# A change to a kernel

A Trainium2 kernel in raw Bass. Each change is traced through the code before it is run; then its result is given, and at the end why.

## The inputs

From the reference program:

~~~python
kernel_name = 'mk_flamingo_gated_d2_seqx_r8_1c8099'
~~~

The reference program's inputs, by name, type and shape:

~~~text
x: float32 [8, 128, 128]
ctx_1024: float32 [8, 128, 128]
mask_BxS2_bf0: bool [8, 128]
g_xattn: float32 [2]
g_ffn: float32 [2]
L0_xattn_Wq: float32 [128, 1024]
L0_xattn_Wk: float32 [128, 1024]
L0_xattn_Wv: float32 [128, 1024]
L0_xattn_Wo: float32 [1024, 128]
L0_xattn_bo: float32 [128]
L0_ffn_gate_w: float32 [12, 128]
L0_ffn_expert_bias: float32 [12]
L0_ffn_w1: float32 [8, 256, 128]
L0_ffn_w2: float32 [8, 128, 256]
L1_xattn_Wq: float32 [128, 128]
L1_xattn_bq: float32 [128]
L1_xattn_Wk: float32 [128, 128]
L1_xattn_bk: float32 [128]
L1_xattn_Wv: float32 [128, 128]
L1_xattn_bv: float32 [128]
L1_xattn_Wo: float32 [128, 128]
L1_xattn_bo: float32 [128]
L1_ffn_router_w: float32 [128, 8]
L1_ffn_router_b: float32 [8]
L1_ffn_routed_w1: float32 [8, 128, 64]
L1_ffn_routed_w3: float32 [8, 128, 64]
L1_ffn_routed_w2: float32 [8, 64, 128]
L1_ffn_shared_w1: float32 [2, 128, 64]
L1_ffn_shared_w3: float32 [2, 128, 64]
L1_ffn_shared_w2: float32 [2, 64, 128]
~~~

## The kernel

This version passes the check below. Parts that the changes do not touch are left out, as marked.

~~~python
import math
from contextlib import ExitStack
import concourse.bass as bass
from concourse import mybir
F32 = mybir.dt.float32
F32R = mybir.dt.float32r
BF16 = mybir.dt.bfloat16
U8 = mybir.dt.uint8
ALU = mybir.AluOpType
ACT = mybir.ActivationFunctionType
X = mybir.AxisListType.X
P = 128
B = 8
T = B * P
HALF = T // 2
HB = B // 2
H4 = 4
G = 4
DH0 = 64
SCALE0 = DH0 ** -0.5
DH1 = 8
SCALE1 = DH1 ** -0.5
GR = H4 * DH1
# ... lines 24 to 28 left out
MASKED = -float(2 ** 100)
EPS = 1e-5
N0 = 6
N1 = 2
def build(nc, x, ctxT, mask, g_x, g_f, w0, wo0, bo0, gw0, gb0, f0w1, f0w2,
          wqk1, bqk1, wv1, bv1, wo1, bo1, gw1, gb1, f1w13, f1w2,
          ident, causal, head_row, rev0, rev1, out):
    with ExitStack() as ctx:
        def sb(name, shape, dt=F32):
            return ctx.enter_context(nc.sbuf_tensor(name, shape, dt))
        def sem(name):
            return ctx.enter_context(nc.semaphore(name))
# ... lines 41 to 108 left out
        gate_dram = nc.dram_tensor("gate_dram", (4, E0, HALF), F32, kind="Internal").ap()
        bank = [ctx.enter_context(nc.psum_tensor(f"bank{i}", [P, 512], F32)) for i in range(8)]
        S_BANK, T_BANK, M_BANK, O_BANK, L_BANK = bank[0:2], bank[2:4], bank[4:6], bank[6], bank[7]
        def heads(b):
            return b[:, :].rearrange("p (h k) -> p h k", h=H4)
        def half(h):
            return slice(HALF * h, HALF * (h + 1))
        def seqs(h):
            return slice(HB * h, HB * (h + 1))
        def part_of_weights(n, part):
            if part == "v":
                return slice(512, 768), at[0]["wv_split"]
            return slice(0, 512 if n == 0 else 256), at[n]["w_split"]
        TILES1 = 2 * G * HB
        K_LO, Q_LO = slice(GR, 2 * GR), slice(2 * GR, 4 * GR)
        def by_seq(ap):
            return ap[:].rearrange("p (b k) -> p b k", b=HB)
        def bank1(r, j):
            return O_BANK if r < 2 else M_BANK[j]
        def pair1(u):
            return u if u < C1 else (u - 1) % C1
        def added(u):
            return u - u // E0F
        in_x, in_ctx, in_w, in_mask, in_misc, in_f0, in_w1, in_f1 = (
            sem(n) for n in ("in_x", "in_ctx", "in_w", "in_mask", "in_misc", "in_f0", "in_w1", "in_f1"))
        consts, ctx_hi, ctx_split, mask_done, tanh_done = (
            sem(n) for n in ("consts", "ctx_hi", "ctx_split", "mask_done", "tanh_done"))
        order = {e: [sem(f"{e}_order"), 0] for e in ("dve", "pool")}
        def link(eng, name, ins):
            c = order[name]
            c[1] += 1
            ins.then_inc(c[0], 1)
            eng.wait_ge(c[0], c[1])
        def named(prefix, names):
            return {n: sem(f"{prefix}_{n}") for n in names.split()}
# ... lines 144 to 154 left out
        def _(sp):
            def spread(dst, src, n, s):
                sp.dma_start(dst, src.rearrange("(a t) -> a t", a=1).to_broadcast([P, n])).then_inc(s, 16)
# ... lines 158 to 173 left out
            def row(src, i):
                return src[i] if isinstance(i, int) else src[bass.ds(i, 1)].rearrange("a p n -> (a p) n")
            def attention_weights(n, w_src, width, wo_src, wo_dst, b_src=None):
                a = at[n]
                def step(s, i, ahead):
                    if ahead is not None:
                        sp.wait_ge(a["w_split"], 2 * s + 2)
                        if n == 0:
                            sp.wait_ge(a["wv_split"], 2 * s + 2)
                        sp.dma_start(w_raw[:, 0:width], row(w_src, ahead)).then_inc(a["w_in"], 16)
                        if b_src is not None:
                            sp.wait_ge(a["b_split"], s + 1)
                            sp.dma_start(b_raw[:], row(b_src, ahead)).then_inc(a["b_in"], 16)
                    if not (isinstance(s, int) and s == 0):
                        sp.wait_ge(a["y_p"], s)
                    sp.dma_start(wo_dst, row(wo_src, i)).then_inc(a["wo_in"], 16)
                step(0, 0, 1)
                with sp.Fori(1, G - 1) as i:
                    step(i, i, i + 1)
                step(G - 1, G - 1, 0)
                with sp.Fori(0, G - 1) as i:
                    step(i + G, i, i + 1)
                step(2 * G - 1, G - 1, None)
            def expert_weights(n, w_src, w2_src):
                f, steps, width = ex[n], w_src.shape[0], w2_src.shape[2]
# ... lines 199 to 206 left out
            def group_weights1(r):
                a = at[1]
                if r:
                    sp.wait_ge(a["w_split"], 2 * r)
                sp.dma_start(w_raw[:, 0:256], wqk1[r % G]).then_inc(a["w_in"], 16)
                if r:
                    sp.wait_ge(a["b_split"], r)
                sp.dma_start(b_raw[:], bqk1[r % G]).then_inc(a["b_in"], 16)
# ... lines 215 to 234 left out
                sp.dma_start(out.rearrange("b t d -> t b d")[:, seqs(h), :], xn[:, seqs(h), :]).then_inc(stored, 16)
            sp.wait_ge(stored, 32)
        @block.gpsimd
        def _(pool):
            g = nc.gpsimd
            def constants(values):
                for dst, value in values:
                    g.memset(dst, value).then_inc(consts, 1)
            def split_experts(n, piece):
                f, w = ex[n], (E0F if n == 0 else C1) * 2 * P // 4
                sl = slice(w * piece, w * (piece + 1))
                pool.wait_ge(f["w_hi"], piece + 1)
                g.tensor_tensor(ew_lo[:, sl], ew_raw[:, sl], ew_hi[:, sl].bitcast(F32), ALU.subtract
                                ).then_inc(f["w_lo"], 1)
            def split_lo(n, s, part):
                sl, done = part_of_weights(n, part)
                pool.wait_ge(done, 2 * s + 1)
                g.tensor_tensor(w_lo[:, sl], w_raw[:, sl], w_hi[:, sl].bitcast(F32), ALU.subtract
                                ).then_inc(done, 1)
            def norm(n, h):
                s = ln[n]
                pool.wait_ge(s["stat"], h + 1)
                if n == h == 0:
                    pool.wait_ge(consts, 3)
                link(pool, "pool", g.tensor_scalar(var_eps[:, seqs(h)], mv[:, seqs(h), 1], EPS, None, ALU.add))
                g.tensor_tensor(rstd[:, seqs(h)], var_eps[:, seqs(h)], neg_half[:, seqs(h)], ALU.pow
                                ).then_inc(s["rstd"], 1)
            def best_difference(n, h):
                pool.wait_ge(ex[n]["diff"], h + 1)
                g.tensor_tensor(rs[:, 3, :], euler[:], rs[:, 2, :], ALU.pow).then_inc(ex[n]["ediff"], 1)
            def zero_experts(h):
                pool.wait_ge(ex[0]["gate"], 2 * h + 2)
                g.tensor_tensor(xz[:, seqs(h), :], xn[:, seqs(h), :],
                                wzero[:, seqs(h)].unsqueeze(2).to_broadcast([P, HB, P]), ALU.mult
                                ).then_inc(ln[2]["xz"], 1)
            def normalise(a, s, t, flat=False):
                pool.wait_ge(a["rsum"], HB * s + t + 1)
                if t >= 2 or flat and s:
                    pool.wait_ge(a["probsT_p"], HB * s + t - 1)
                g.tensor_tensor(probs_n[:, t % 2], probs[:, t % 2],
                                rsum[:, t % 2, :].unsqueeze(2).to_broadcast([P, H4, P]), ALU.mult
                                ).then_inc(a["probs_n"], 1)
            def main0(s, ahead, layer=None, diff=False):
                for t in range(HB):
                    normalise(at[0], s, t)
                    if t == 1 and ahead:
                        split_lo(0, s + 1, "kq")
                    if t == 2 and layer:
                        norm(*layer)
                    if t == 2 and diff:
                        best_difference(0, 0)
                    if t == 2 and ahead:
                        split_lo(0, s + 1, "v")
            def attention0(layers):
                for h in range(2):
                    main0(G * h, True, layers[h])
                    split_experts(0, 2 * h)
                    main0(G * h + 1, True, diff=h)
                    split_experts(0, 2 * h + 1)
                    if h:
                        zero_experts(0)
                    with pool.Fori(G * h + 2, G * h + G - h) as s:
                        main0(s, True)
                main0(2 * G - 1, False)
            def keys1(r):
                a = at[1]
                pool.wait_ge(a["k_hi"], r + 1)
                g.tensor_tensor(k1f[:, r % 2], k1f[:, r % 2], by_seq(k1hi).bitcast(F32), ALU.subtract
                                ).then_inc(a["k_s"], 1)
            def queries1(r):
                a = at[1]
                pool.wait_ge(a["q_hi"], r + 1)
                if r > 1:
                    pool.wait_ge(a["scores"], HB * (r - 1))
                g.tensor_tensor(by_seq(q1s[:, r % 2]), q1f, by_seq(q1hi).bitcast(F32), ALU.subtract
                                ).then_inc(a["q_ready"], 1)
            def slots1(hooks):
                for q in range(-1, TILES1):
                    s, t = divmod(q, HB)
                    if q + 1 < TILES1:
                        normalise(at[1], (q + 1) // HB, (q + 1) % HB, flat=True)
                    if q >= 0:
                        if t == 2 and s + 2 < 2 * G:
                            keys1(s + 2)
                        if t == 2 and s + 3 < 2 * G:
                            split_lo(1, s + 3, "kq")
                        if t == 3 and s + 2 < 2 * G:
                            queries1(s + 2)
                    for hook in hooks.get((s, t), ()):
                        hook()
            def expert(n, u):
                f = ex[n]
                if n == 0 and u % E0F:
                    pool.wait_ge(f["y_g"], u + 1)
                    h, e = divmod(u, E0F)
                    if e > 1:
                        pool.wait_ge(f["acc"], added(u - 1))
                    g.tensor_tensor(accT[:, half(h)], accT[:, half(h)], y_g[:, u % 2, :], ALU.add
                                    ).then_inc(f["acc"], 1)
            def experts(n, hooks):
                for u in range(2 * (E0F if n == 0 else C1)):
                    expert(n, u)
                    if u in hooks:
                        hooks[u]()
            constants(((neg_half[:], -0.5), (euler[:], math.e), (kpad[:], 0.0)))
            norm(0, 0)
            split_lo(0, 0, "kq")
            constants(((vpad[:], 0.0), (k1hi[:].bitcast(F32), 0.0), (q1hi[:].bitcast(F32), 0.0), (oT1[:], 0.0),
                       (wo1_st[:], 0.0), (bscale[:, 0:1], SCALE1), (bscale[:, 1:2], 1.0)))
            split_lo(0, 0, "v")
            attention0(((0, 1), (1, 0)))
            pool.wait_ge(at[0]["scores"], 2 * G * HB)
            g.memset(v1pad, 0.0).then_inc(at[1]["v_zero"], 1)
            split_lo(1, 0, "kq")
            experts(0, {0: lambda: norm(1, 1), 4: lambda: best_difference(0, 1), 6: lambda: zero_experts(1),
                        E0F: lambda: norm(2, 0), E0F + 1: lambda: keys1(0), E0F + 4: lambda: split_lo(1, 1, "kq"),
                        E0F + 5: lambda: queries1(0), E0F + 6: lambda: keys1(1),
                        E0F + 7: lambda: (split_lo(1, 2, "kq"), queries1(1))})
            slots1({(0, 2): [lambda: norm(2, 1)], (0, 1): [lambda: split_experts(1, 0)],
                    (1, 2): [lambda: split_experts(1, 1)], (2, 2): [lambda: split_experts(1, 2)],
                    (3, 2): [lambda: split_experts(1, 3)], (4, 2): [lambda: norm(3, 0)], (5, 3): [lambda: best_difference(1, 0)]})
            norm(3, 1)
            experts(1, {1: lambda: best_difference(1, 1)})
        @block.scalar
        def _(act):
            sc = nc.scalar
            def split_experts(n, piece):
                f, w = ex[n], (E0F if n == 0 else C1) * 2 * P // 4
                sl = slice(w * piece, w * (piece + 1))
                act.wait_ge(f["w_in"], 16)
                if n and piece == 0:
                    act.wait_ge(ex[0]["h_p"], 4 * E0F)
                sc.activation(ew_hi[:, sl], ew_raw[:, sl], ACT.Copy).then_inc(f["w_hi"], 1)
            def split_hi(n, s, part, used):
                sl, done = part_of_weights(n, part)
                if used is not None:
                    act.wait_ge(*used)
                act.wait_ge(at[n]["w_in"], 16 * s + 16)
                sc.activation(w_hi[:, sl], w_raw[:, sl], ACT.Copy).then_inc(done, 1)
            def xnT_hi_copy(n, h):
                act.wait_ge(ln[n]["xnT_p"], h + 1)
                sc.activation(xnT_hi[:, half(h)], L_BANK[:], ACT.Copy).then_inc(ln[n]["xnT_hi"], 1)
            def softmax(a, s, t, flat=False):
                act.wait_ge(a["nmax"], HB * s + t + 1)
                if t >= 2 or flat and s:
                    act.wait_ge(a["probs_n"], HB * s + t - 1)
                for h in range(H4):
                    sc.activation(probs[:, t % 2, h, :], heads(S_BANK[t % 2])[:, h, :], ACT.Exp,
                                  bias=nmax[:, t % 2, h:h + 1], accum_out=sums[:, t % 2, h:h + 1]
                                  ).then_inc(a["exp"], 1)
            def queries0(s, p):
                a = at[0]
                act.wait_ge(a["proj"], N0 * s + 2 * p + 2)
                sc.activation(qT[:, p, :], M_BANK[1][:], ACT.Copy, scale=SCALE0).then_inc(a["q_ready"], 1)
            def values0(s, j):
                a = at[0]
                act.wait_ge(a["proj"], N0 * s + 5 + j)
                dst = vpad[:, 2 * j:2 * j + 2].rearrange("p b (c h) d -> p (b c) (h d)", h=2)
                src = M_BANK[j][:].rearrange("p (m d) -> p m d", m=4)
                for hh in range(2):
                    sc.activation(dst[:, :, 192 * hh:192 * hh + DH0], src[:, :, DH0 * hh:DH0 * (hh + 1)], ACT.Copy
                                  ).then_inc(a["v_ready"], 1)
            def keys1(r):
                a = at[1]
                act.wait_ge(a["k_p"], r + 1)
                if r == 0:
                    act.wait_ge(at[0]["o_p"], 2 * G * HB)
                elif r > 1:
                    act.wait_ge(a["k_ready"], H4 * (r - 1))
                act.wait_ge(a["b_split"], r + 1)
                sc.activation(k1f[:, r % 2], bank1(r, 0)[:].rearrange("p (b k) -> p b k", b=HB), ACT.Identity,
                              bias=bqk[:, 1:2]).then_inc(a["k_free"], 1)
            def queries1(r):
                a = at[1]
                act.wait_ge(a["q_p"], r + 1)
                if r:
                    act.wait_ge(a["q_ready"], r)
                sc.activation(q1f, bank1(r, 1)[:].rearrange("p (b k) -> p b k", b=HB), ACT.Identity,
                              bias=bqk[:, 0:1], scale=SCALE1).then_inc(a["q_free"], 1)
            def probsT1(s):
                a = at[1]
                act.wait_ge(a["probsT_p"], HB * s + 3)
                act.wait_ge(a["o_p"], HB * s + 1)
                sc.activation(probsT[:, 0], heads(T_BANK[0]), ACT.Copy).then_inc(a["probsT_a"], 1)
            def slots1(hooks):
                for q in range(-1, TILES1):
# ... lines 421 to 432 left out
                    for hook in hooks.get((s, t), ()):
                        hook()
            def main0(s, ahead):
                a = at[0]
                for t in range(HB):
                    softmax(a, s, t)
                    if t < 2:
                        values0(s, t)
                    if t == 1 and ahead:
                        split_hi(0, s + 1, "kq", (a["proj"], N0 * s + 4))
                    if t == 2 and ahead:
                        split_hi(0, s + 1, "v", (a["proj"], N0 * s + 6))
            def gates_out(n, h):
                f, rows = ex[n], E0 if n == 0 else E1S
                act.wait_ge(f["gateT_p"], h + 1)
                if h or n:
                    prev, k = (ex[n], 16 * h) if h else (ex[0], 32)
                    act.wait_ge(prev["gate_out"], k)
                sc.activation(gateT[0:rows, :], L_BANK[0:rows, :], ACT.Copy).then_inc(f["gateT"], 1)
                act.wait_ge(f["gateT"], h + 1)
                act.dma_start(gate_dram[2 * n + h, 0:rows, :], gateT[0:rows, :]).then_inc(f["gate_out"], 16)
# ... lines 454 to 469 left out
            def attention0():
                for h in range(2):
                    for p in range(2):
                        queries0(G * h, p)
                    main0(G * h, True)
                    split_experts(0, 2 * h)
                    queries0(G * h + 1, 0)
                    xnT_hi_copy(h, 1 - h)
                    queries0(G * h + 1, 1)
                    main0(G * h + 1, True)
                    split_experts(0, 2 * h + 1)
                    if h == 0:
                        with act.Fori(2, G) as s:
                            for p in range(2):
                                queries0(s, p)
                            main0(s, True)
                for s in (G + 2, G + 3):
                    queries0(s, 0)
                    queries0(s, 1)
                    main0(s, s < 2 * G - 1)
                    if s == G + 2:
                        gates_out(0, 0)
                gates_in_(0, 0)
            def expert(n, u):
                f = ex[n]
                for c in range(C0 if n == 0 else 1):
                    act.wait_ge(f["h_p"], 2 * u + c + 1)
                    if u >= 2:
                        act.wait_ge(f["y_p"], u - 1)
                    sc.activation(hid[:, u % 2, c, :], bank[2 * (u % 2) + c][:], ACT.Silu).then_inc(f["hid"], 1)
            def experts(n, hooks):
                steps = E0F if n == 0 else C1
                for u in range(2 * steps):
                    expert(n, u)
                    for hook in hooks.get(u, ()):
                        hook()
            def split_ctx(h):
                act.wait_ge(in_ctx, 16 * h + 16)
                sc.activation(ctxT_hi[:, half(h)], ctx_f[:, half(h)], ACT.Copy).then_inc(ctx_hi, 1)
            split_ctx(0)
            split_hi(0, 0, "kq", None)
            xnT_hi_copy(0, 0)
            split_hi(0, 0, "v", None)
            act.wait_ge(in_misc, 80)
            sc.activation(tanh_g[:], gates_in[:], ACT.Tanh).then_inc(tanh_done, 1)
# ... lines 515 to 532 left out
        def _(dve):
            v = nc.vector
            def residual_stats(n, h):
                s = ln[n]
                if n > 0:
                    dve.wait_ge(s["accT_t"], h + 1)
                    p_out = L_BANK[:].rearrange("p (b d) -> p b d", b=HB)
                    if n == 1 and h == 0:
                        dve.wait_ge(tanh_done, 1)
                    if n == 2:
                        dve.wait_ge(s["xz"], h + 1)
                        link(dve, "dve", v.tensor_tensor(xz[:, seqs(h), :], xz[:, seqs(h), :], p_out, ALU.add))
                        p_out = xz[:, seqs(h), :]
                    g = {1: 0, 2: 2, 3: 1}[n]
                    link(dve, "dve", v.scalar_tensor_tensor(
                        x_sb[:, seqs(h), :], p_out, tanh_g[:, g:g + 1], x_sb[:, seqs(h), :], ALU.mult, ALU.add))
                for b in range(HB * h, HB * (h + 1)):
                    ins = v.bn_stats(stats[:, b, :], x_sb[:, b, :])
                link(dve, "dve", ins)
                for b in range(HB * h, HB * (h + 1)):
                    ins = v.bn_aggr(mv[:, b, :], stats[:, b, :])
                ins.then_inc(s["stat"], 1)
            def normed(n, h):
                dve.wait_ge(ln[n]["rstd"], h + 1)
                dve.wait_ge(ln[n]["stat"], h + 1)
                for b in range(HB * h, HB * (h + 1)):
                    v.tensor_scalar(xn[:, b, :], x_sb[:, b, :], mv[:, b, 0:1], rstd[:, b:b + 1],
                                    ALU.subtract, ALU.mult).then_inc(ln[n]["xn"], 1)
            def xnT_lo_copy(n, h):
                s = ln[n]
                dve.wait_ge(s["xnT_hi"], h + 1)
                v.tensor_tensor(xnT_lo[:, half(h)], L_BANK[:], xnT_hi[:, half(h)].bitcast(F32), ALU.subtract
                                ).then_inc(s["xnT"], 1)
                if n % 2:
                    v.tensor_copy(xnT[:, half(h)], L_BANK[:]).then_inc(s["xnT"], 1)
            def route_best(n, h, parts=(0, 1)):
                f, ne = ex[n], E0 if n == 0 else E1
                t_ = lambda k: rt[:, k, :, 0:ne]
                wide = lambda ap: ap.unsqueeze(2).to_broadcast([P, HB, ne])
                over = lambda r: r[:].unsqueeze(1).to_broadcast([P, HB, ne])
                L = logit[:, :, 0:ne]
                def first_best(src, best, onehot):
                    link(dve, "dve", v.tensor_reduce(rs[:, best, :], src, X, ALU.max))
                    link(dve, "dve", v.tensor_tensor(t_(2), src, wide(rs[:, best, :]), ALU.is_equal))
                    link(dve, "dve", v.tensor_tensor(t_(2), t_(2), over(rev_sb[n]), ALU.mult))
                    link(dve, "dve", v.tensor_reduce(rs[:, 7, :], t_(2), X, ALU.max))
                    link(dve, "dve", v.tensor_tensor(t_(onehot), t_(2), wide(rs[:, 7, :]), ALU.is_equal))
                if 0 in parts:
                    dve.wait_ge(f["logit_p"], h + 1)
                    link(dve, "dve", v.tensor_tensor(
                        L, L_BANK[:, 0:HB * ne].rearrange("p (b e) -> p b e", e=ne), over(gb_sb[n]), ALU.add))
                    first_best(L, 0, 0)
                if 1 in parts:
                    link(dve, "dve", v.scalar_tensor_tensor(t_(3), t_(0), -3.0e38, L, ALU.mult, ALU.add))
                    first_best(t_(3), 1, 1)
                    v.tensor_tensor(rs[:, 2, :], rs[:, 1, :], rs[:, 0, :], ALU.subtract).then_inc(f["diff"], 1)
            def route_gates(n, h):
                f, ne = ex[n], E0 if n == 0 else E1
                t_ = lambda k: rt[:, k, :, 0:ne]
                wide = lambda ap: ap.unsqueeze(2).to_broadcast([P, HB, ne])
                dve.wait_ge(f["ediff"], h + 1)
                link(dve, "dve", v.tensor_scalar(rs[:, 4, :], rs[:, 3, :], 1.0, None, ALU.add))
                link(dve, "dve", v.reciprocal(rs[:, 5, :], rs[:, 4, :]))
                link(dve, "dve", v.tensor_tensor(rs[:, 6, :], rs[:, 5, :], rs[:, 3, :], ALU.mult))
                v.tensor_tensor(t_(4), t_(0), wide(rs[:, 5, :]), ALU.mult)
                link(dve, "dve", v.tensor_tensor(t_(5), t_(1), wide(rs[:, 6, :]), ALU.mult))
                if n == 1 and h == 0:
                    v.memset(gate[:, :, E1:E1S], 1.0)
                v.tensor_tensor(gate[:, :, 0:ne], t_(4), t_(5), ALU.add).then_inc(f["gate"], 1)
                if n == 0:
                    dve.wait_ge(f["gate"], 2 * h + 1)
                    v.tensor_reduce(wzero[:, seqs(h)], gate[:, :, E0F:E0], X, ALU.add).then_inc(f["gate"], 1)
            def tile_max(a, s, t):
                dve.wait_ge(a["scores"], HB * s + t + 1)
                v.tensor_reduce(nmax[:, t % 2, :], heads(S_BANK[t % 2]), X, ALU.max, negate=True
                                ).then_inc(a["nmax"], 1)
            def tile_rsum(a, s, t, flat=False):
                dve.wait_ge(a["exp"], H4 * (HB * s + t + 1))
                if t >= 2 or flat and s:
                    dve.wait_ge(a["probs_n"], HB * s + t - 1)
                v.reciprocal(rsum[:, t % 2, :], sums[:, t % 2, :]).then_inc(a["rsum"], 1)
            def tile_probsT(a, s, t):
                dve.wait_ge(a["probsT_p"], HB * s + t + 1)
                if t >= 2:
                    dve.wait_ge(a["o_p"], HB * s + t - 1)
                v.tensor_copy(probsT[:, t % 2], heads(T_BANK[t % 2])).then_inc(a["probsT"], 1)
            def tile_probsT1(s, t):
                a = at[1]
                dve.wait_ge(a["probsT_p"], HB * s + t + 1)
                if t >= 2 or s:
                    dve.wait_ge(a["o_p"], HB * s + t - 1)
                v.tensor_copy(probsT[:, t % 2], heads(T_BANK[t % 2])).then_inc(a["probsT"], 1)
            def tile_oT(n, s, t):
                a = at[n]
                if n and s and t == 0:
                    dve.wait_ge(a["y_p"], s)
                dve.wait_ge(a["o_p"], HB * s + t + 1)
                if n == 0:
                    v.tensor_copy(oT[:, :, P * t:P * (t + 1)], O_BANK[:, 0:2 * P].rearrange("p (a q) -> p a q", a=2)
                                  ).then_inc(a["oT"], 1)
                else:
                    v.tensor_copy(oT1[0:GR, P * t:P * (t + 1)], O_BANK[0:GR, 0:P]).then_inc(a["oT"], 1)
            def add_output(n, s, first, h):
                a = at[n]
                dve.wait_ge(a["y_p"], s + 1)
                if first:
                    v.tensor_scalar(accT[:, half(h)], M_BANK[0][:], col[:, n:n + 1], None, ALU.add).then_inc(a["acc"], 1)
                else:
                    dve.wait_ge(a["acc"], s)
                    v.tensor_tensor(accT[:, half(h)], M_BANK[0][:], accT[:, half(h)], ALU.add).then_inc(a["acc"], 1)
            def keys0(s, p):
                a = at[0]
                dve.wait_ge(a["proj"], N0 * s + 2 * p + 1)
                src = M_BANK[0][:].rearrange("p (b k) -> p b k", b=HB)
                for hh in range(2):
                    rows = slice(DH0 * hh, DH0 * (hh + 1))
                    v.tensor_copy(kpad[rows, p, :, hh, :], src[rows]).then_inc(a["k_ready"], 1)
            def tail_and_keys0(s, tail):
                a = at[0]
                if tail:
                    tile_rsum(a, s - 1, 3)
                keys0(s, 0)
                if tail:
                    tile_probsT(a, s - 1, 2)
                    tile_oT(0, s - 1, 1)
                keys0(s, 1)
                if tail:
                    tile_probsT(a, s - 1, 3)
                    tile_oT(0, s - 1, 2)
                    tile_oT(0, s - 1, 3)
            def biases1(s):
                a = at[1]
                dve.wait_ge(a["b_in"], 16 * s + 16)
                if s:
                    dve.wait_ge(a["q_free"], s)
                v.tensor_tensor(bqk[:], b_raw[:], bscale[:], ALU.mult).then_inc(a["b_split"], 1)
            def values_all1(h):
                a = at[1]
                dve.wait_ge(a["v_p"], h + 1)
                dve.wait_ge(in_w1, 32)
                v.tensor_tensor(v1_sb, (M_BANK[1] if h else O_BANK)[:].rearrange("p (b d) -> p b d", b=HB),
                                bv1_sb[:].unsqueeze(1).to_broadcast([P, HB, P]), ALU.add).then_inc(a["v_sb"], 1)
            def values1(r):
                a = at[1]
                dve.wait_ge(a["v_sb"], r // G + 1)
                if r == 0:
                    dve.wait_ge(a["v_zero"], 1)
                if r > 1:
                    dve.wait_ge(a["o_p"], HB * (r - 1))
                for hd in range(H4):
                    c = GR * (r % G) + DH1 * hd
                    v.tensor_copy(v1pad[:, r % 2, :, hd, DH1 * hd:DH1 * (hd + 1)], v1_sb[:, :, c:c + DH1]
                                  ).then_inc(a["v_ready"], 1)
            def key_hi1(r):
                a = at[1]
                dve.wait_ge(a["k_free"], r + 1)
                if r:
                    dve.wait_ge(a["k_s"], r)
                v.tensor_copy(by_seq(k1hi)[K_LO], k1f[K_LO, r % 2]).then_inc(a["k_hi"], 1)
            def query_hi1(r):
                a = at[1]
                dve.wait_ge(a["q_free"], r + 1)
                if r:
                    dve.wait_ge(a["q_ready"], r)
                v.tensor_copy(by_seq(q1hi)[Q_LO], q1f[Q_LO]).then_inc(a["q_hi"], 1)
            def spread_keys1(r, head_pair):
                a = at[1]
                dve.wait_ge(a["k_s"], r + 1)
                if r > 1:
                    dve.wait_ge(a["scores"], HB * (r - 1))
                for hd in head_pair:
                    v.tensor_scalar(k1pad[:, r % 2, :, hd, :], k1f[:, r % 2], col[:, 2 + hd:3 + hd], None, ALU.mult
                                    ).then_inc(a["k_ready"], 1)
            def slots1(hooks):
                a = at[1]
                for q in range(-2, TILES1 + 1):
                    s, t = divmod(q, HB)
                    if q + 2 < TILES1:
                        tile_max(a, (q + 2) // HB, (q + 2) % HB)
                    if 0 <= q + 1 < TILES1:
                        tile_rsum(a, (q + 1) // HB, (q + 1) % HB, True)
                    if 0 <= q < TILES1 and t != 2:
                        tile_probsT1(s, t)
                    if q >= 0 and t == 2 and s:
                        add_output(1, s - 1, (s - 1) % G == 0, (s - 1) // G)
                    if q >= 1:
                        tile_oT(1, (q - 1) // HB, (q - 1) % HB)
                    if q >= 0:
                        ahead = s + 2 < 2 * G
                        if t == 0 and 2 <= s + 1 < 2 * G:
                            spread_keys1(s + 1, (2, 3))
                        if t == 1 and ahead:
                            key_hi1(s + 2)
                        if t == 1 and 2 <= s + 1 < 2 * G:
                            values1(s + 1)
                        if t == 2 and ahead:
                            query_hi1(s + 2)
                        if t == 3 and ahead:
                            spread_keys1(s + 2, (0, 1))
                        if t == 3 and s + 3 < 2 * G:
                            biases1(s + 3)
                        if t == 3 and s == G - 2:
                            values_all1(1)
                    for hook in hooks.get((s, t), ()):
                        hook()
                add_output(1, 2 * G - 1, False, 1)
            def main0(s, other, first, after_max2=None, after_rsum1=None, after_rsum2=None, end=None):
                a = at[0]
                tile_max(a, s, 0)
                tile_max(a, s, 1)
                tile_rsum(a, s, 0)
                tile_max(a, s, 2)
                if after_max2:
                    after_max2()
                if other is not None:
                    add_output(0, s - 1, first, other)
                tile_rsum(a, s, 1)
                if after_rsum1:
                    after_rsum1()
                tile_probsT(a, s, 0)
                tile_max(a, s, 3)
                tile_rsum(a, s, 2)
                if after_rsum2:
                    after_rsum2()
                tile_probsT(a, s, 1)
                tile_oT(0, s, 0)
                if end:
                    end()
            def attention0():
                tail_and_keys0(0, False)
                split_ctx(1)
                make_mask(1)
                main0(0, None, False, after_rsum2=lambda: residual_stats(0, 1), end=lambda: normed(0, 1))
                tail_and_keys0(1, True)
                xnT_lo_copy(0, 1)
                main0(1, 0, True)
                with dve.Fori(2, G) as s:
                    tail_and_keys0(s, True)
                    main0(s, 0, False)
                tail_and_keys0(G, True)
                main0(G, 0, False, after_rsum2=lambda: residual_stats(1, 0), end=lambda: normed(1, 0))
                tail_and_keys0(G + 1, True)
                xnT_lo_copy(1, 0)
                main0(G + 1, 1, True, after_max2=lambda: route_best(0, 0, (0,)),
                      after_rsum1=lambda: route_best(0, 0, (1,)))
                tail_and_keys0(G + 2, True)
                main0(G + 2, 1, False, after_max2=lambda: route_gates(0, 0))
                tail_and_keys0(G + 3, True)
                main0(G + 3, 1, False)
                s, a = 2 * G - 1, at[0]
                tile_rsum(a, s, 3)
                tile_probsT(a, s, 2)
                tile_oT(0, s, 1)
                tile_probsT(a, s, 3)
                tile_oT(0, s, 2)
                tile_oT(0, s, 3)
                add_output(0, s, False, 1)
            def expert0(u):
                f, h, e = ex[0], u // E0F, u % E0F
                if e % 2 == 0:
                    dve.wait_ge(gates_back[e // 2], 16 * (h + 1))
                dve.wait_ge(f["y_p"], u + 1)
                if e == 0:
                    v.tensor_tensor(accT[:, half(h)], M_BANK[u % 2][:], gbc[h][:, e, :], ALU.mult).then_inc(f["y_g"], 1)
                else:
                    if u > 2:
                        dve.wait_ge(f["acc"], added(u - 2))
                    v.tensor_tensor(y_g[:, u % 2, :], M_BANK[u % 2][:], gbc[h][:, e, :], ALU.mult
                                    ).then_inc(f["y_g"], 1)
            def expert1_hidden(u):
                f, h, e, side = ex[1], u // C1, pair1(u), u % 2
                dve.wait_ge(f["hid"], u + 1)
                dve.wait_ge(f["h_p"], 2 * u + 2)
                up = v.tensor_tensor(hid[:, side, 1, :], hid[:, side, 0, :], bank[2 * side + 1][:], ALU.mult)
                if e == C1 - 1:
                    up.then_inc(f["up"], 2)
                else:
                    up.then_inc(f["up"], 1)
                    dve.wait_ge(gates_back[4], 32 * (h + 1))
                    dve.wait_ge(f["up"], 2 * u + 1)
                    v.tensor_tensor(hid[:, side, 1, :], hid[:, side, 1, :], gbc[h][:, e, :], ALU.mult
                                    ).then_inc(f["up"], 1)
            def expert1_output(u):
                f, h, e = ex[1], u // C1, u % C1
                dve.wait_ge(f["y_p"], u + 1)
                if e == 0:
                    v.tensor_copy(accT[:, half(h)], M_BANK[u % 2][:]).then_inc(f["acc"], 1)
                else:
                    dve.wait_ge(f["acc"], u)
                    v.tensor_tensor(accT[:, half(h)], M_BANK[u % 2][:], accT[:, half(h)], ALU.add
                                    ).then_inc(f["acc"], 1)
            def finish(h):
                dve.wait_ge(fin_t, h + 1)
                v.scalar_tensor_tensor(xn[:, seqs(h), :], L_BANK[:].rearrange("p (b d) -> p b d", b=HB),
                                       tanh_g[:, 3:4], x_sb[:, seqs(h), :], ALU.mult, ALU.add).then_inc(fin, 1)
            dve.wait_ge(in_x, 16)
            residual_stats(0, 0)
            def split_ctx(h):
                dve.wait_ge(ctx_hi, h + 1)
                v.tensor_tensor(ctxT_lo[:, half(h)], ctx_f[:, half(h)], ctxT_hi[:, half(h)].bitcast(F32), ALU.subtract
                                ).then_inc(ctx_split, 1)
            split_ctx(0)
            normed(0, 0)
            dve.wait_ge(in_w, 16)
            v.tensor_copy(id_bf[:], id_sb[:]).then_inc(mask_done, 1)
            xnT_lo_copy(0, 0)
            def make_mask(h):
                dve.wait_ge(in_mask, 32)
                v.scalar_tensor_tensor(maskb[:, seqs(h), :], by_seq(mask_u8[:, half(h)]), MASKED,
                                       causal_sb[:].unsqueeze(1).to_broadcast([P, HB, P]), ALU.mult, ALU.min
                                       ).then_inc(mask_done, 1)
# ... lines 844 to 847 left out
            attention0()
            hooks = {0: lambda: residual_stats(1, 1), 1: lambda: normed(1, 1), 3: lambda: xnT_lo_copy(1, 1),
                     4: lambda: route_best(0, 1), 5: lambda: route_gates(0, 1),
                     E0F - 1: lambda: biases1(0), E0F: lambda: residual_stats(2, 0),
                     E0F + 1: lambda: (normed(2, 0), key_hi1(0)),
                     E0F + 2: lambda: values_all1(0),
                     E0F + 3: lambda: (xnT_lo_copy(2, 0), spread_keys1(0, range(H4))),
# ... lines 855 to 863 left out
            dve.wait_ge(consts, 10)
            slots1({(0, 2): [lambda: residual_stats(2, 1)], (0, 3): [lambda: normed(2, 1)],
                    (1, 1): [lambda: xnT_lo_copy(2, 1)], (4, 2): [lambda: residual_stats(3, 0)],
                    (4, 3): [lambda: normed(3, 0)], (5, 1): [lambda: xnT_lo_copy(3, 0)],
                    (5, 3): [lambda: route_best(1, 0)], (6, 0): [lambda: route_gates(1, 0)]})
            hooks = {0: lambda: xnT_lo_copy(3, 1), 1: lambda: (route_best(1, 1), route_gates(1, 1)),
                     C1 + 1: lambda: finish(0)}
            residual_stats(3, 1)
            expert1_hidden(0)
            normed(3, 1)
            for u in range(2 * C1):
                if u + 1 < 2 * C1:
# ... lines 876 to 881 left out
        def _(pe):
            mm = nc.tensor.matmul
            def three(out_, w, m):
                mm(out_, w[0], m[0], start=True, stop=False)
                mm(out_, w[0], m[1], start=False, stop=False)
                return mm(out_, w[1], m[0], start=False, stop=True)
            def four_transposes(src):
                for b in range(HB):
                    ins = nc.tensor.transpose(L_BANK[:, P * b:P * (b + 1)], src(b), id_sb[:])
                return ins
            def acc_transposes(done, h):
                four_transposes(lambda b: accT[:, HALF * h + P * b:HALF * h + P * (b + 1)]).then_inc(done, 1)
            def xn_transposes(n, h):
                pe.wait_ge(ln[n]["xn"], HB * (h + 1))
                four_transposes(lambda b: xn[:, HB * h + b, :]).then_inc(ln[n]["xnT_p"], 1)
            def logits(n, h):
                ne = E0 if n == 0 else E1
                pe.wait_ge(ln[2 * n + 1]["xnT"], 2 * (h + 1))
                for b in range(HB):
                    o = HALF * h + P * b
                    ins = mm(L_BANK[:, ne * b:ne * (b + 1)], xnT[:, o:o + P], gw_sb[n][:], start=True, stop=True)
                ins.then_inc(ex[n]["logit_p"], 1)
            def gate_transposes(n, h):
                rows = E0 if n == 0 else E1S
                pe.wait_ge(ex[n]["gate"], (2 if n == 0 else 1) * (h + 1))
                for b in range(HB):
                    ins = nc.tensor.transpose(L_BANK[0:rows, P * b:P * (b + 1)], gate[:, b, 0:rows], id_sb[:])
                ins.then_inc(ex[n]["gateT_p"], 1)
# ... lines 910 to 937 left out
            def scores0(s, h, t):
# ... lines 939 to 947 left out
                mm(heads(sb_), id_bf[:], maskb[:, HB * h + t, :].unsqueeze(1).to_broadcast([P, H4, P]),
                   start=True, stop=False)
                for p in range(2):
                    ins = mm(sb_[:, 256 * p:256 * (p + 1)], qT[:, p, P * t:P * (t + 1)],
                             kpad[:, p, t, :, :].rearrange("p h k -> p (h k)"), start=False, stop=(p == 1))
                ins.then_inc(a["scores"], 1)
            def scores1(s, t):
# ... lines 955 to 963 left out
            def transposed1(q):
                s, t = divmod(q, HB)
                if t == 2:
                    pe.wait_ge(at[1]["probsT_a"], s + 1)
                else:
                    pe.wait_ge(at[1]["probsT"], (HB - 1) * s + min(t + 1, HB - 1))
# ... lines 970 to 998 left out
            def output(n, s, bank_read):
# ... lines 1000 to 1008 left out
                ins.then_inc(a["y_p"], 1)
            def junction0(s, h, tail, after_turn3=None):
                key_or_query0(s, h, 0, 0)
                if tail:
                    turn(0, s - 1, 2)
                key_or_query0(s, h, 0, 1)
                if tail:
                    values(0, s - 1, 1)
                key_or_query0(s, h, 1, 0)
                if tail:
                    turn(0, s - 1, 3)
                if after_turn3:
                    after_turn3()
                if tail:
                    values(0, s - 1, 2)
                key_or_query0(s, h, 1, 1)
                if tail:
                    values(0, s - 1, 3)
            def keys1(r):
                a = at[1]
                pe.wait_ge(a["w_split"], 2 * r + 2)
                if r == 0:
                    pe.wait_ge(at[0]["oT"], 2 * G * HB)
                elif r == 1:
                    pe.wait_ge(a["q_free"], 1)
                elif r == 2:
                    pe.wait_ge(ex[0]["y_g"], 2 * E0F)
                elif r == 3:
                    pe.wait_ge(a["k_free"], 3)
                else:
                    pe.wait_ge(a["acc"], r - 3)
                three(bank1(r, 0)[:], (w_hi[:, P:2 * P], w_lo[:, P:2 * P]),
                      [m[:, half(r // G)] for m in (ctxT_hi, ctxT_lo)]).then_inc(a["k_p"], 1)
# ... lines 1042 to 1066 left out
            def slots1(hooks):
                for q in range(-2, TILES1 + 1):
                    s, t = divmod(q, HB)
                    if q + 2 < TILES1:
                        scores1((q + 2) // HB, (q + 2) % HB)
                    if 0 <= q < TILES1:
                        turn(1, s, t)
                    if 0 <= q < TILES1:
                        if t == 2 and s == G - 2:
                            values_all1(1)
                        if t == 1 and s:
                            output(1, s - 1, (at[1]["k_free"], s + 3) if s + 2 < 2 * G else
                                   (at[1]["acc"], s - 1))
                    if q >= 1:
                        values(1, (q - 1) // HB, (q - 1) % HB)
                    if q >= 0 and t == 0 and s + 2 < 2 * G:
                        queries1(s + 2)
                    if q >= -1 and t == 3 and s + 3 < 2 * G:
                        keys1(s + 3)
                    for hook in hooks.get((s, t), ()):
                        hook()
                output(1, 2 * G - 1, (at[1]["acc"], 2 * G - 1))
            def main0(s, h, add, after_v=None, after_scores3=None, end=None):
                a = at[0]
                scores0(s, h, 0)
                project_values0(s, h, 0)
                scores0(s, h, 1)
                project_values0(s, h, 1)
                if after_v:
                    after_v()
                scores0(s, h, 2)
                if add:
                    output(0, s - 1, (a["v_ready"], 4 * s + 2))
                turn(0, s, 0)
                scores0(s, h, 3)
                if after_scores3:
                    after_scores3()
                turn(0, s, 1)
                values(0, s, 0)
                if end:
                    end()
            def attention0():
                junction0(0, 0, False)
                main0(0, 0, False)
                def second_half_in():
                    pe.wait_ge(ln[0]["xnT"], 1)
                    xn_transposes(0, 1)
                junction0(1, 0, True, second_half_in)
                main0(1, 0, True)
                with pe.Fori(2, G) as s:
                    junction0(s, 0, True)
                    main0(s, 0, True)
                def first_half_back():
                    pe.wait_ge(at[0]["acc"], G)
                    pe.wait_ge(ln[0]["xnT"], 2)
                    acc_transposes(ln[1]["accT_t"], 0)
                junction0(G, 1, True)
                main0(G, 1, True, after_scores3=first_half_back)
                junction0(G + 1, 1, True, lambda: xn_transposes(1, 0))
                main0(G + 1, 1, True, after_v=lambda: logits(0, 0))
                junction0(G + 2, 1, True)
                main0(G + 2, 1, True, after_scores3=lambda: gate_transposes(0, 0))
                junction0(G + 3, 1, True)
                main0(G + 3, 1, True)
                s = 2 * G - 1
                turn(0, s, 2)
                values(0, s, 1)
                turn(0, s, 3)
                values(0, s, 2)
                values(0, s, 3)
                output(0, s, (at[0]["v_ready"], 4 * s + 4))
            def expert_hidden(n, u):
                f, side, h = ex[n], u % 2, u // (E0F if n == 0 else C1)
                e = u % E0F if n == 0 else pair1(u)
                if u == 0:
                    pe.wait_ge(f["w_hi"], 4)
                    pe.wait_ge(f["w_lo"], 4)
                if u >= 2:
                    if n == 0:
                        pe.wait_ge(f["hid"], 2 * (u - 1))
                    else:
                        pe.wait_ge(f["up"], 2 * (u - 1))
                for c in range(2):
                    o = 2 * P * e + P * c
                    three(bank[2 * side + c][:], (ew_hi[:, o:o + P], ew_lo[:, o:o + P]),
                          [m[:, half(h)] for m in (xnT_hi, xnT_lo)]).then_inc(f["h_p"], 1)
            def expert_output(n, u):
                f, side, e = ex[n], u % 2, u % E0F if n == 0 else pair1(u)
                if u == 0:
                    pe.wait_ge(f["wo_in"], 16)
                if u >= 2:
                    pe.wait_ge(f["y_g"] if n == 0 else f["acc"], u - 1)
                elif u == 0:
                    pe.wait_ge(at[n]["acc"], 2 * G)
                if n == 0:
                    pe.wait_ge(f["hid"], 2 * (u + 1))
                    for c in range(C0):
                        ins = mm(M_BANK[side][:], ew2[:, e, c, :], hid[:, side, c, :],
                                 start=(c == 0), stop=(c == C0 - 1))
                else:
                    pe.wait_ge(f["up"], 2 * (u + 1))
                    ins = mm(M_BANK[side][:], ew2[:, e, 0, :], hid[:, side, 1, :], start=True, stop=True)
                ins.then_inc(f["y_p"], 1)
            def experts(n, hooks):
                steps = 2 * (E0F if n == 0 else C1)
                expert_hidden(n, 0)
                for u in range(steps):
                    if u in hooks:
                        hooks[u]()
                    if u + 1 < steps:
                        expert_hidden(n, u + 1)
                    expert_output(n, u)
            def sums_back(m, h, complete, bank_read):
                pe.wait_ge(*complete)
                pe.wait_ge(*bank_read)
                acc_transposes(ln[m]["accT_t"] if m < 4 else fin_t, h)
            pe.wait_ge(in_w, 16)
            xn_transposes(0, 0)
            attention0()
            experts(0, {
                0: lambda: sums_back(1, 1, (at[0]["acc"], 2 * G), (ex[0]["gateT"], 1)),
                3: lambda: xn_transposes(1, 1),
                5: lambda: logits(0, 1),
                7: lambda: gate_transposes(0, 1),
                E0F: lambda: keys1(0),
                E0F + 1: lambda: sums_back(2, 0, (ex[0]["acc"], added(E0F - 1)), (ex[0]["gateT"], 2)),
# ... lines 1193 to 1195 left out
            slots1({(0, 0): [lambda: sums_back(2, 1, (ex[0]["acc"], added(2 * E0F - 1)), (ln[2]["xnT"], 1))],
                    (1, 0): [lambda: xn_transposes(2, 1)],
                    (4, 2): [lambda: sums_back(3, 0, (at[1]["acc"], G), (ln[2]["xnT"], 2))],
                    (5, 0): [lambda: xn_transposes(3, 0)], (5, 2): [lambda: logits(1, 0)],
                    (6, 2): [lambda: gate_transposes(1, 0)]})
            sums_back(3, 1, (at[1]["acc"], 2 * G), (ex[1]["gateT"], 1))
            experts(1, {
                1: lambda: xn_transposes(3, 1),
                2: lambda: logits(1, 1),
                3: lambda: gate_transposes(1, 1),
                C1 + 1: lambda: sums_back(4, 0, (ex[1]["acc"], C1), (ex[1]["gateT"], 2))})
            sums_back(4, 1, (ex[1]["acc"], 2 * C1), (fin, 1))
def kernel(**inp):
    import numpy as np
    import concourse.bacc as bacc
    from concourse.bass_utils import run_bass_kernel_spmd as run
    a = {k: np.asarray(v) for k, v in inp.items()}
    t = np.ascontiguousarray
# ... lines 1214 to 1217 left out
    quad = np.arange(P) // GR
    head_row = ((np.arange(P)[:, None] % GR // DH1 == np.arange(H4)[None, :])
                & (np.arange(P)[:, None] < 3 * GR)).astype(np.float32)
    group = lambda bias: np.tile(bias.reshape(G, GR), (1, 4)).T
    four = lambda w: np.tile(w.reshape(G, GR, P).transpose(0, 2, 1), (1, 1, 4))
    arrays = {
# ... lines 1224 to 1237 left out
        "ident": np.eye(P, dtype=np.float32),
        "causal": np.where(np.arange(P)[None, :] > np.arange(P)[:, None], MASKED, 0.0).astype(np.float32),
        "head_row": head_row,
        "rev0": np.arange(E0, 0, -1).astype(np.float32), "rev1": np.arange(E1, 0, -1).astype(np.float32),
    }
    nc = bacc.Bacc("TRN2", target_bir_lowering=False, num_devices=1)
    args = {k: nc.dram_tensor(f"in_{k}", v.shape, mybir.dt.from_np(v.dtype), kind="ExternalInput").ap()
            for k, v in arrays.items()}
    out = nc.dram_tensor("out_x", (B, P, P), F32, kind="ExternalOutput").ap()
# ... lines 1247 to 1250 left out
~~~

## The check

Each version is built for the chip and then run in the instruction-level simulator with its race detector on. The run must end, and the outputs must be finite and agree with the reference within bounds. A version can fail by a data race, a semaphore race, a deadlock, NaN or inf, wrong values, a read of memory that it has not written, or a refusal by the build. The simulator fills memory that was never written with NaN and refuses most reads of bytes that still belong to an earlier tile.

## Change 1, to the kernel above

~~~diff
--- before.py
+++ after.py
@@ -291,11 +291,12 @@
                     split_experts(0, 2 * h)
                     main0(G * h + 1, True, diff=h)
                     split_experts(0, 2 * h + 1)
-                    if h:
-                        zero_experts(0)
-                    with pool.Fori(G * h + 2, G * h + G - h) as s:
-                        main0(s, True)
-                main0(2 * G - 1, False)
+                    if h == 0:
+                        with pool.Fori(2, G) as s:
+                            main0(s, True)
+                main0(G + 2, True)
+                zero_experts(0)
+                main0(G + 3, False)
             def keys1(r):
                 a = at[1]
                 pool.wait_ge(a["k_hi"], r + 1)
@@ -647,7 +648,7 @@
                 for hh in range(2):
                     rows = slice(DH0 * hh, DH0 * (hh + 1))
                     v.tensor_copy(kpad[rows, p, :, hh, :], src[rows]).then_inc(a["k_ready"], 1)
-            def tail_and_keys0(s, tail):
+            def tail_and_keys0(s, tail, between=None):
                 a = at[0]
                 if tail:
                     tile_rsum(a, s - 1, 3)
@@ -655,6 +656,8 @@
                 if tail:
                     tile_probsT(a, s - 1, 2)
                     tile_oT(0, s - 1, 1)
+                if between:
+                    between()
                 keys0(s, 1)
                 if tail:
                     tile_probsT(a, s - 1, 3)
@@ -736,14 +739,12 @@
                     for hook in hooks.get((s, t), ()):
                         hook()
                 add_output(1, 2 * G - 1, False, 1)
-            def main0(s, other, first, after_max2=None, after_rsum1=None, after_rsum2=None, end=None):
+            def main0(s, other, first, after_rsum1=None, after_rsum2=None):
                 a = at[0]
                 tile_max(a, s, 0)
                 tile_max(a, s, 1)
                 tile_rsum(a, s, 0)
                 tile_max(a, s, 2)
-                if after_max2:
-                    after_max2()
                 if other is not None:
                     add_output(0, s - 1, first, other)
                 tile_rsum(a, s, 1)
@@ -756,27 +757,25 @@
                     after_rsum2()
                 tile_probsT(a, s, 1)
                 tile_oT(0, s, 0)
-                if end:
-                    end()
             def attention0():
                 tail_and_keys0(0, False)
                 split_ctx(1)
                 make_mask(1)
-                main0(0, None, False, after_rsum2=lambda: residual_stats(0, 1), end=lambda: normed(0, 1))
-                tail_and_keys0(1, True)
+                main0(0, None, False, after_rsum2=lambda: residual_stats(0, 1))
+                tail_and_keys0(1, True, lambda: normed(0, 1))
                 xnT_lo_copy(0, 1)
                 main0(1, 0, True)
                 with dve.Fori(2, G) as s:
                     tail_and_keys0(s, True)
                     main0(s, 0, False)
                 tail_and_keys0(G, True)
-                main0(G, 0, False, after_rsum2=lambda: residual_stats(1, 0), end=lambda: normed(1, 0))
-                tail_and_keys0(G + 1, True)
+                main0(G, 0, False, after_rsum2=lambda: residual_stats(1, 0))
+                tail_and_keys0(G + 1, True, lambda: normed(1, 0))
                 xnT_lo_copy(1, 0)
-                main0(G + 1, 1, True, after_max2=lambda: route_best(0, 0, (0,)),
-                      after_rsum1=lambda: route_best(0, 0, (1,)))
+                main0(G + 1, 1, True, after_rsum1=lambda: route_best(0, 0, (0,)),
+                      after_rsum2=lambda: route_best(0, 0, (1,)))
                 tail_and_keys0(G + 2, True)
-                main0(G + 2, 1, False, after_max2=lambda: route_gates(0, 0))
+                main0(G + 2, 1, False, after_rsum2=lambda: route_gates(0, 0))
                 tail_and_keys0(G + 3, True)
                 main0(G + 3, 1, False)
                 s, a = 2 * G - 1, at[0]
@@ -1125,7 +1124,7 @@
                 junction0(G + 1, 1, True, lambda: xn_transposes(1, 0))
                 main0(G + 1, 1, True, after_v=lambda: logits(0, 0))
                 junction0(G + 2, 1, True)
-                main0(G + 2, 1, True, after_scores3=lambda: gate_transposes(0, 0))
+                main0(G + 2, 1, True, end=lambda: gate_transposes(0, 0))
                 junction0(G + 3, 1, True)
                 main0(G + 3, 1, True)
                 s = 2 * G - 1
~~~

### Trace

1. Hunks in order.
   - Pool `attention0`: the loop for s=2,3 stays under `h == 0`. The one-trip `Fori(6, 7)` becomes a plain `main0(G + 2, True)`. `zero_experts(0)` (xn, wzero, xz; semaphores gate and xz) moves from before s=6 to after it.
   - Vector `tail_and_keys0`: a `between` hook, placed before `keys0(s, 1)`.
   - Vector `main0`: `after_max2` and `end` go.
   - Vector `attention0`: `normed(0,1)` and `normed(1,0)` (xn, semaphore xn) move into the next step's tail. `route_best(0,0)` part 0 (logit, rt, rs, L_BANK) goes to after rsum1 and part 1 to after rsum2. `route_gates(0,0)` (gate, wzero) goes to after rsum2 of s=6.
   - TensorE: `gate_transposes(0,0)` (L_BANK) goes from `after_scores3` to `end` of s=6.

2. Pool trips with G=4. Before: s=0,1, loop 2,3, then 4,5, zero, loop 6, then 7. After: 0,1, loop 2,3, then 4,5, then 6, zero, 7. `split_lo` still covers s+1=1..7, since s=6 is called with True and s=7 with False. `normalise` depends on s only through wait values such as `HB * s + t + 1` (25 for s=6, t=0). `split_experts(0, 2h)` and `(0, 2h+1)` keep their places, so pieces 0..3 occur in order. Counts are unchanged.

3. Arguments. The PE `main0` already has `end=None` and calls it after `values(0, s, 0)`. Every printed Vector call that used `after_max2` or `end` was rewritten. Nothing passes a missing name.

4. Does `normed(0,1)` in the tail of s=1 block TensorE for ever? PE in `junction0(1, ...)` issues key(0,0), turn(0,2), query(0,1), values(0,1), key(1,0), turn(0,3), then waits in `xn_transposes(0, 1)` for xn >= 8. Before `normed`, Vector needs exp 16 (rsum 3), proj 7 (`keys0(1,0)`), probsT_p 3 and o_p 2. The last three come from PE instructions issued ahead of the xn wait, and exp 16 comes from ACT's `main0(0)`. The bodies of `key_or_query0`, `turn` and `values` are left out, so their inner waits are not settled. On the printed side, what bank reuse in key(1,0) would need is `keys0(1,0)`, which Vector issues before the hook. What turn(0,3) needs is Pool's normalise of t=3, which follows rsum 4 at the top of the tail. Nothing printed before the xn wait depends on `keys0(1, 1)`, the first item behind the hook.

5. Does `normed(0,1)` receive its statistics? It waits `rstd` >= 2 and `stat` >= 2. `residual_stats(0,1)` runs after rsum2 of s=0. Pool at t=2 of s=0 executes `norm(*layer)` with (0,1), whose stat wait is 2. Pool's normalise t=2 needs rsum 3, issued just before those statistics. The chain is complete before Vector reaches the tail.

6. ACT in that interval: `queries0(1,0)`, `xnT_hi_copy(0,1)`, `queries0(1,1)`. The copy waits for xnT_p 2, incremented by the transposes after xn 8. Vector's `xnT_lo_copy(0,1)` comes after the whole tail and waits xnT_hi 2. In the tail, `keys0(1,1)` needs proj 9 (key(1,0), already issued), while the last probsT and oT items need turn(0,3), values(0,2) and values(0,3). values(0,3) stands behind query(1,1), whose M_BANK[1] reuse may need `queries0(1,0)`; ACT issues that ahead of the hi copy. There is no ring.

7. The same for `normed(1,0)` at s=5: xn >= 4 of layer 1, stat from `residual_stats(1,0)` at s=4, Pool `norm(1,0)` at t=2 of s=4. PE's `first_half_back` wait of acc >= 4 is met by `add_output(0, 3, ...)`, which Vector runs in `main0(4)` ahead of rsum1. Write-after-read on xn[seqs 0]: the layer-0 transposes read it long before, with xnT_p, xnT_hi and `xnT_lo_copy(0,0)` in between. Each `normed` write depends on the mv and rstd waits it carries, so those are not lost by the move.

8. Routing at s=5. PE issues logits after the second value projection and waits xnT >= 2, given by `xnT_lo_copy(1, 0)` ahead of Vector's `main0(5)`. Part 0 waits logit_p 1 after rsum1: available. Part 1 follows; its inputs were closed by `link` waits. Does Pool stall on diff before giving Vector something it needs? Pool's `best_difference` stands after normalise t=2, which needs rsum 23, and Vector issues that rsum just before the hook with part 1. Vector needs nothing further from Pool to reach `diff`. The next normalise, t=3, needs only a later rsum.

9. Gates at s=6. `route_gates` waits ediff 1, from Pool's s=5. It stands behind `tile_probsT(6,0)`, `tile_max(6,3)` and rsum2. PE supplies turn(6,0) and scores 3 before its own gate wait, now the last thing in `main0(6)`. `values(0, 6, 0)` needs probsT of t=0, which Vector writes before the hook. So PE reaches `end`, Vector raises gate to 1, waits on it, then to 2, and the transposes proceed. Vector's later probsT(6,1) uses turn 1, issued before `end`.

10. L_BANK around the later transposes. Its logits are read by route_best part 0, ahead of gate 2 through linked waits. The next reader is ACT's `gates_out(0,0)`, after ACT `main0(6)`, waiting gateT_p 1. ACT's softmax t=3 there needs nmax for t=3 and probs_n for t=1, neither behind the transposes. The next printed L_BANK writer is `sums_back(1, 1, ...)`, which waits `(ex[0]["gateT"], 1)`. No overlap of engines on that bank appears.

11. `zero_experts(0)` waits gate 2, which covers wzero as written by the `tensor_reduce`. xn[seqs 0] was finished before the transposes that produced the logits. Can another writer get in because it is later? `normed(2,0)` follows `residual_stats(2,0)`, which waits `s["xz"]` >= 1 before touching xz. `normed(1,1)` writes the other half. Vector's gate does not wait for Pool's s=6 tail, and Pool's normalise t=3 needs rsum 28, first in `tail_and_keys0(7, True)`, behind no xz wait. The allocation of xz is left out.

12. Same-engine neighbours on Vector. The Trainium skill states that a same-engine read after write needs a semaphore. `normed` now follows `tile_oT` and precedes `keys0`, neither of which shares bytes with it. `route_best` part 0 follows a reciprocal into rsum, and `route_gates` likewise; each reads other tensors and waits on linked or cross-engine increments.

13. Weighing: no operand, shape or total count changed, and each moved wait is met by instructions ahead of it. The riskiest new access is the xn write inside the tail while PE stands at xn >= 8; it closes because turn 2, values 1 and key(0,0) precede `after_turn3()`. Some risk stays in the unprinted bodies of `turn`, `values` and `key_or_query0`. The forecast is a pass.

Verdict before the run: it passes the check (chance of passing: 92 in 100).

### Result

The version passed the check.

## Why change 1 passed

A near version deadlocked:

~~~text
DeadlockException: Deadlock detected!
simulate(): machine quiescent with 42 timeline(s) still parked — deadlock:
  core 0 I-135: parked on SemWait { wait: SyncWait { sync_type: semaphore, id: 164, ant_name: Some("a0_y_p"), wait_mode: sem_ge_imm, wait_value: Some(7), wait_reg: None }, receive_overhead_ns: 0 }
  core 0 I-1759: parked on SemWait { wait: SyncWait { sync_type: semaphore, id: 160, ant_name: Some("a0_probsT_p"), wait_mode: sem_ge_imm, wait_value: Some(25), wait_reg: None }, receive_overhead_ns: 7 }
[cut]
~~~

From that version to this one:

~~~diff
--- before.py
+++ after.py
@@ -292,9 +292,10 @@
                     main0(G * h + 1, True, diff=h)
                     split_experts(0, 2 * h + 1)
-                    if h:
-                        zero_experts(0)
-                    with pool.Fori(G * h + 2, G * h + G - h) as s:
-                        main0(s, True)
-                main0(2 * G - 1, False)
+                    if h == 0:
+                        with pool.Fori(2, G) as s:
+                            main0(s, True)
+                main0(G + 2, True)
+                zero_experts(0)
+                main0(G + 3, False)
             def keys1(r):
                 a = at[1]
~~~

The easiest place to break is Pool's wait in `zero_experts(0)`, `pool.wait_ge(ex[0]["gate"], 2 * h + 2)`, that is gate >= 2. Vector now raises gate in `route_gates(0, 0)` after rsum2 of s=6, behind `tile_probsT(a, s, 0)`. That copy waits probsT_p >= HB * 6 + 0 + 1 = 25, which needs TensorE's turn of tile (6, 0) and therefore Pool's `normalise` of that tile.

In the near version `zero_experts(0)` stood before s=6 on Pool. Pool waited for gate, gate waited behind probsT_p 25, and that waited for Pool. The message shows `a0_probsT_p` at 25, likely Vector's copy. `a0_y_p` at 7 is likely the sync queue's `sp.wait_ge(a["y_p"], s)` at s=7, a bystander. The message names no engine, and the body of `turn` is left out.

Here `main0(G + 2, True)` precedes `zero_experts(0)`, so the tile is normalised first. Pool's last normalise of s=6 needs rsum 28, which Vector gives after the gates without waiting on xz. In the kernel before the change the early `zero_experts(0)` was safe because `after_max2` put `route_gates` ahead of `tile_probsT(6, 0)`. The rule comes from the code: each queue runs its waits in order, so no wait may stand ahead of work that its own increment needs.

On a chip. No chip run of this version is shown, and a pass in the simulator leaves that open.

The trace in hindsight. The forecast was right. Steps 9 and 11 hold the deciding order but only in part: step 9 says "PE supplies turn(6,0)" without naming Pool's normalise of that tile, the link that deadlocked the near version. Step 11 clears only the s=6 tail, rsum 28.

Step 8 is false in "needs only a later rsum": Pool's normalise of (5, 3) also waits probsT_p >= 4 * 5 + 3 - 1 = 22.

Steps 4, 6 and 9 rested partly on left-out `turn`, `values` and `key_or_query0`; step 11 left xz's allocation open. The pass settles for the simulator that none of these bodies closes a ring and that the checker found no race on xz.

To carry over. When a producer moves later on one in-order queue, follow everything now ahead of it back to the queue that waits for it, and check that this wait does not stand before work which that chain needs.
